# A change to a kernel

A Trainium2 kernel in raw Bass. Each change is traced through the code before it is run; then its result is given, and at the end why.

## The inputs

From the reference program:

~~~python
kernel_name = 'mk_decoder_postln_d1_seqx_r8_e1b203'
~~~

The reference program's inputs, by name, type and shape:

~~~text
x: float32 [1, 1024, 128]
ctx_1024: float32 [1, 6404, 128]
mask_SxS2_ik0: int32 [1024, 6404]
L0_attn_Wq: float32 [128, 128]
L0_attn_bq: float32 [128]
L0_attn_Wk: float32 [128, 8]
L0_attn_bk: float32 [8]
L0_attn_Wv: float32 [128, 8]
L0_attn_bv: float32 [8]
L0_attn_Wo: float32 [128, 128]
L0_attn_bo: float32 [128]
L0_xattn_Wq: float32 [128, 128]
L0_xattn_bq: float32 [128]
L0_xattn_Wk: float32 [128, 128]
L0_xattn_bk: float32 [128]
L0_xattn_Wv: float32 [128, 128]
L0_xattn_bv: float32 [128]
L0_xattn_Wo: float32 [128, 128]
L0_xattn_bo: float32 [128]
L0_ffn_router_w: float32 [8, 128]
L0_ffn_router_b: float32 [8]
L0_ffn_expert_w: float32 [8, 128, 128]
L0_ffn_expert_b: float32 [8, 128]
~~~

## The kernel

This version passes the check below. Parts that the changes do not touch are left out, as marked.

~~~python
from contextlib import ExitStack
from functools import partial
import concourse.bass as bass
from concourse import mybir
F32 = mybir.dt.float32
BF16 = mybir.dt.bfloat16
I32 = mybir.dt.int32
U8 = mybir.dt.uint8
ALU = mybir.AluOpType
ACT = mybir.ActivationFunctionType
AX = mybir.AxisListType
ds = bass.ds
P = 128
D = 128
Q = 1024
QT = Q // P
HEADS = 16
DH = D // HEADS
GH = 2
NG = HEADS // GH
KEYS = 6404
PAIR = 256
NP = -(-KEYS // PAIR)
KPAD = NP * PAIR
FRONT = KPAD - KEYS
NB = KPAD // P
SELF_PAIRS = Q // PAIR
MIN_PAIRS = 3
SPLIT = 3
SROWS = SPLIT * SPLIT * DH
PEN = SROWS
MAXROW = SROWS + 1
KR = MAXROW + SPLIT
CH = GH * PAIR // P
NBANK = GH * QT * PAIR // 512
E = 8
EPS = 1e-5
SCALE = float(DH) ** -0.5
PENALTY = -(2.0 ** 100)
VW = DH + 1
def decoder_layer(nc, t, out):
    ctx = ExitStack()
    with ctx:
        def sb(name, shape, dt=F32):
            return ctx.enter_context(nc.sbuf_tensor(name, shape, dt))
        def ps(name, shape):
            return ctx.enter_context(nc.psum_tensor(name, shape, F32))
        def sem(name):
            return ctx.enter_context(nc.semaphore(name))
        def dram(name, shape, dt):
            return nc.dram_tensor(name, shape, dt, kind="Internal").ap()
# ... lines 52 to 54 left out
        wq_x, wk_x, wv_x, wo_x = (sb(n, [P, D]) for n in ("wq_x", "wk_x", "wv_x", "wo_x"))
        wk_s, wv_s = sb("wk_s", [P, DH]), sb("wv_s", [P, DH])
        bq_s, bq_x, bk_x = sb("bq_s", [P, 1]), sb("bq_x", [P, 1]), sb("bk_x", [P, 1])
# ... lines 58 to 60 left out
        bo = sb("bo", [P, D])
        ident = sb("ident", [P, P])
        penI = sb("penI", [P, P], BF16)
        ones = sb("ones", [P, P], BF16)
        zrow = sb("zrow", [P, 512], BF16)
        Qs = sb("Qs", [P, HEADS, Q], BF16)
        Kself = sb("Kself", [P, Q], BF16)
        Kx = sb("Kx", [P, 3, GH, KPAD], BF16)
        prob = sb("prob", [P, CH, Q])
        Vs = sb("Vs", [P, Q // P, VW])
        Vx = sb("Vx", [P, NB, HEADS, VW])
        vst = sb("vst", [P, 2, GH, VW])
        real = sb("real", [P, NB])
        ctxs = sb("ctxs", [P, PAIR])
        kf = sb("kf", [P, PAIR])
        kr = sb("kr", [P, PAIR])
        vf = sb("vf", [P, 2, D])
        kp = sb("kp", [P, SPLIT, PAIR], BF16)
        gint = sb("gint", [P, QT, PAIR], I32)
        grow = sb("grow", [P, QT, PAIR], BF16)
        gcol = sb("gcol", [P, QT, PAIR], BF16)
        mx = sb("mx", [P, 2, GH * QT])
        mxt = sb("mxt", [P, GH * QT])
# ... lines 84 to 88 left out
        attn = sb("attn", [P, QT, D])
        cnt = sb("cnt", [P, NB])
        lp = sb("lp", [P, 2 * NB], BF16)
        sm = sb("sm", [P, 2, NP])
        down = sb("down", [P, NP])
        steer = sb("steer", [1, 4], I32)
        sc1 = sb("sc1", [P, 8])
        penr = sb("penr", [NB, P], BF16)
# ... lines 97 to 115 left out
        acc = Kx[:, 2, 1, :]
# ... lines 117 to 122 left out
        ST = [ps(f"ST{n}", [P, Q]) for n in range(2)]
        SR_BANK = (0, 1, 2, 0, 1, 2, 0, 1)
        SR_BACK = (2, 2, 4, 3, 3, 3, 3, 3)
        SR = [ps(f"SR{n}", [P, 512]) for n in range(2)]
        O = ps("O", [P, 512])
        M = ps("M", [P, 512])
        SR.append(M)
        sems = {n_: sem(n_) for n_ in (
            "in_x in_r bo_added in_w cst0 cst q_out k_out k_in krow s_k_ready s_k_ev s_k_parts s_v_ready vs_ones vs_made "
            "mask_in0 mask_in1 mask_used mask_added mask_counts counted flags flag_sums steered pen_made "
            "ctx_in x_k_ready x_k_ev x_k_parts kd_out x_v_ready vf_made vx_made kx_in0 kx_in1 kx_in2 "
            "v_staged grow_in grow_ready grow_free gcol_in gcol_ready gcol_free dve_chain "
            "passed we_in logits shifted router_exp coef coefT coefT_copied y_all y_bias f_sum f_res f_stats f_var f_std "
            "out_done stored").split()}
        for a_ in "sx":
            for n_ in ("q_ready q_parts q_in0 q_in row_ready row_free mx mx_turned mx_copied mx_chain mx_parts "
                       "max_in0 max_in1 col_ready exp pv o_copied o_turned rden normed aT aT_copied y res "
                       "stats var std x xT xT_copied").split():
                sems[f"{a_}_{n_}"] = sem(f"{a_}_{n_}")
        def S(name):
            return sems[name]
        block = ctx.enter_context(nc.Block())
        def kstack(a, g, rows, hh, start, size):
            if a == "s":
                return Kself[0:rows, ds(start, size)]
            return Kx[0:rows, g % 3, hh, ds(start, size)]
        def loop(eng, start, end):
            if isinstance(end, int):
                yield from range(start, end)
            else:
                with eng.Fori(start, end) as i:
                    yield i
        def at(eng, value):
            return value if isinstance(value, int) else eng.snap(value)
        def wait_count(eng, semaphore, value):
            eng.wait_ge(semaphore, value)
            eng.sem_inc(S("passed"), 1)
        def pe_attention(pe, a, n, n1, general):
            rows_r = SROWS if a == "s" else SROWS + 1
            def row_bank(g, U, i, j):
                pe.wait_ge(S(a + "_row_free"), U * NBANK + (j + 3 - SR_BACK[j]))
                hh = j // (NBANK // GH)
                for r in range(2):
                    qt = 2 * (j % (NBANK // GH)) + r
                    o = SR[SR_BANK[j]][:, r * PAIR:(r + 1) * PAIR]
                    mm = nc.tensor.matmul(o, Qs[0:rows_r, GH * g + hh, qt * P:(qt + 1) * P],
                                          kstack(a, g, rows_r, hh, i * PAIR, PAIR),
                                          start=True, stop=not general, skip_group_check=True)
                    if general:
                        mm = nc.tensor.matmul(o, penI[:, :], grow[:, qt, :], start=False, stop=True,
                                              skip_group_check=True)
                mm.then_inc(S(a + "_row_ready"), 1)
            def row_begin(U):
                if general:
                    pe.wait_ge(S("grow_ready"), U + 1)
            def row_end():
                if general:
                    pe.drain().then_inc(S("grow_free"), 1)
# ... lines 181 to 199 left out
            def values(T, i, b, back=0):
                pe.wait_ge(S(a + "_exp"), T * CH + (GH * b + GH + 2 - CH * back))
                if a == "x":
                    pe.wait_ge(S("v_staged"), T * 2 + (b + 1 - 2 * back))
                for hh in range(GH):
                    for half in range(2):
                        r = 32 * (2 * hh + half)
                        v = Vs[:, 2 * i + b, :] if a == "s" else vst[:, b, hh, :]
                        mm = nc.tensor.matmul(O[r:r + VW, :], v,
                                              prob[:, GH * b + hh, half * 512:(half + 1) * 512],
                                              start=False, stop=False, skip_group_check=True)
                mm.then_inc(S(a + "_pv"), 1)
            def clear_o(g):
                if g:
                    pe.wait_ge(S(a + "_o_copied"), g)
                nc.tensor.matmul(O[:, :], zrow[:, 0:P], zrow[:, :], start=True, stop=False,
                                 skip_group_check=True)
            def max_turn(g):
                pe.wait_ge(S(a + "_mx"), n1 * (g + 1))
                if g:
                    pe.wait_ge(S(a + "_mx_copied"), g)
                if g >= 2:
                    pe.wait_ge(S(a + "_normed"), g - 1)
                nc.tensor.transpose(M[0:GH * QT, 0:P], mx[:, g % 2, :], ident[:, :]) \
                    .then_inc(S(a + "_mx_turned"), 1)
            def o_turn(g):
                pe.wait_ge(S(a + "_o_copied"), g + 1)
                pe.wait_ge(S(a + "_mx_copied"), min(g + 2, NG))
                if g:
                    pe.wait_ge(S(a + "_normed"), g)
                for t_ in range(4):
                    mm = nc.tensor.transpose(M[:, t_ * P:(t_ + 1) * P], osb[:, t_ * P:(t_ + 1) * P],
                                             ident[:, :])
                mm.then_inc(S(a + "_o_turned"), 1)
            def loaded(g):
                if g == 1:
                    pe.wait_ge(S(a + "_q_in"), 16 * 9)
                if a == "x":
                    pe.wait_ge(S(f"kx_in{g % 3}"), n * (4 * 16 * (g // 3 + 1)))
# ... lines 239 to 256 left out
            def step(g, T, i, rg, ri, first=False, last=False):
                U = at(pe, T + n + 1) if rg < NG else None
                def rows(j):
                    if rg < NG:
                        row_bank(rg, U, ri, j)
                def before():
                    if not (first and g == 0):
                        values(T, (i - 1) % n if a == "s" else None, 1, back=1)
                if rg < NG:
                    row_begin(U)
                rows(0)
                if first:
                    rows(1), before(), rows(2)
                    pe.wait_ge(S(f"{a}_max_in{g % 2}"), 16 * SPLIT * (g // 2 + 1))
                    column(g, T, i, 0), rows(3), column(g, T, i, 1)
                else:
                    column(g, T, i, 0), rows(1)
                    if last and g + 1 < NG:
                        max_turn(g + 1)
                    before()
                    if last and g + 1 < NG:
                        pe.wait_ge(S(a + "_mx_copied"), g + 2)
                    elif g:
                        pe.wait_ge(S(a + "_normed"), g)
                    rows(2), column(g, T, i, 1), rows(3)
                rows(4), column(g, T, i, 2), rows(5)
                if first:
                    clear_o(g)
                values(T, i, 0), rows(6), column(g, T, i, 3), rows(7)
                if rg < NG:
                    row_end()
                if first and g:
                    if rg < NG:
                        pe.wait_ge(S(a + "_row_free"), U * NBANK + NBANK)
                    o_turn(g - 1)
            for g in range(NG):
                T0 = at(pe, n * g)
                step(g, T0, 0, g + 1, 1, first=True)
                for i in loop(pe, 1, n1):
                    step(g, at(pe, T0 + i), i, g + 1, i + 1)
                if g + 2 < NG:
                    loaded(g + 2)
                step(g, at(pe, T0 + n1), n1, g + 2, 0, last=True)
            values(at(pe, n * NG), n1 if a == "s" else None, 1, back=1)
            o_turn(NG - 1)
        def act_attention(act, a, n):
            def step(T):
                for c in range(CH):
                    act.wait_ge(S(a + "_col_ready"), T * CH + (c + 1))
                    if c % GH == 0:
                        act.wait_ge(S(a + "_pv"), T * 2 + (c // GH + 1))
                    nc.scalar.activation(prob[:, c, :], ST[c % 2][:, :], ACT.Exp).then_inc(S(a + "_exp"), 1)
            def copy_o(g):
                act.wait_ge(S(a + "_pv"), n * (2 * (g + 1)) + 2)
                if g:
                    act.wait_ge(S(a + "_o_turned"), g)
                nc.scalar.copy(osb[:, :], O[:, :]).then_inc(S(a + "_o_copied"), 1)
            for g in range(NG):
                T0 = at(act, n * g)
                if g:
                    copy_o(g - 1)
                step(T0)
                with act.Fori(1, n) as i:
                    step(at(act, T0 + i))
            copy_o(NG - 1)
        def dve_attention(dve, a, n, n1):
            parts = [0]
            def row_max(g, U, j, first):
                dve.wait_ge(S(a + "_row_ready"), U * NBANK + (j + 1))
                o = mx[:, g % 2, 2 * j:2 * j + 2] if first else mxt[:, 2 * j:2 * j + 2]
                nc.vector.tensor_reduce(o, SR[SR_BANK[j]][:, :].rearrange("p (r k) -> p r k", r=2), AX.X,
                                        ALU.max).then_inc(S(a + "_row_free"), 1)
            def row_later(g, U, updates):
                for j in range(NBANK):
                    row_max(g, U, j, False)
                dve.wait_ge(S(a + "_row_free"), U * NBANK + (NBANK + 2))
                nc.vector.tensor_tensor(mx[:, g % 2, :], mx[:, g % 2, :], mxt[:, :], ALU.max) \
                    .then_inc(S(a + "_mx"), 1)
                (dve.wait_ge if a == "s" else partial(wait_count, dve))(S(a + "_mx"), updates)
            def split_max(g):
                def chain(ins):
                    parts[0] += 1
                    ins.then_inc(S(a + "_mx_chain"), 1)
                    dve.wait_ge(S(a + "_mx_chain"), parts[0])
                dve.wait_ge(S(a + "_mx_turned"), g + 1)
                if g:
                    dve.wait_ge(S(f"{a}_max_in{(g - 1) % 2}"), 16 * SPLIT * ((g - 1) // 2 + 1))
                nc.vector.tensor_scalar(negm[:, :], M[0:GH * QT, 0:P], -1.0, None, ALU.mult) \
                    .then_inc(S(a + "_mx_copied"), 1)
                dve.wait_ge(S(a + "_mx_copied"), g + 1)
                chain(nc.vector.tensor_copy(mxp[:, 0, :], negm[:, :]))
                chain(nc.vector.tensor_tensor(negr[:, :], negm[:, :], mxp[:, 0, :], ALU.subtract))
                chain(nc.vector.tensor_copy(mxp[:, 1, :], negr[:, :]))
                chain(nc.vector.tensor_tensor(negm[:, :], negr[:, :], mxp[:, 1, :], ALU.subtract))
                nc.vector.tensor_copy(mxp[:, 2, :], negm[:, :]).then_inc(S(a + "_mx_parts"), 1)
                dve.wait_ge(S(a + "_mx_parts"), g + 1)
            def normalise(g):
                dve.wait_ge(S(a + "_o_turned"), g + 1)
                o = M[:, :].rearrange("p (t h f r) -> p t h f r", t=4, h=GH, f=2)
                nc.vector.reciprocal(rden[:, :, :], M[:, :].rearrange("p (t s r) -> p t s r", t=4, s=4)
                                     [:, :, :, DH]).then_inc(S(a + "_rden"), 1)
                dve.wait_ge(S(a + "_rden"), g + 1)
                rd = rden[:, :, :].rearrange("p t (h f) -> p t h f", h=GH)
                for hh in range(GH):
                    for half in range(2):
                        h0 = (GH * g + hh) * DH
                        ins = nc.vector.tensor_tensor(
                            attn[:, 4 * half:4 * half + 4, h0:h0 + DH], o[:, :, hh, half, 0:DH],
                            rd[:, :, hh, half].unsqueeze(2).to_broadcast([P, 4, DH]), ALU.mult)
                ins.then_inc(S(a + "_normed"), 1)
# ... lines 367 to 375 left out
            for g in range(NG):
                T0 = at(dve, n * g)
                done = at(dve, n1 * (g + 1))
                if g + 1 < NG:
                    row_later(g + 1, at(dve, T0 + n + 1), done + 1)
                if g:
                    normalise(g - 1)
                if g + 1 < NG:
                    for i in loop(dve, 1, n1):
                        row_later(g + 1, at(dve, T0 + n + 1 + i), done + 1 + i)
                    U = at(dve, T0 + n + n)
                    for j in range(NBANK):
                        if g + 2 < NG:
                            row_max(g + 2, U, j, True)
                        if j == 1:
                            split_max(g + 1)
            normalise(NG - 1)
        def sp_max_rows(sp, a, g):
            sp.wait_ge(S(a + "_mx_parts"), g + 1)
            for k in range(SPLIT):
                sp.dma_start(Qs[MAXROW + k:MAXROW + k + 1, GH * g:GH * (g + 1), :]
                             .rearrange("o h (t f) -> o (h t) f", f=P),
                             mxp[:, k, :]).then_inc(S(f"{a}_max_in{g % 2}"), 16)
        def split3(e, src, rest, parts, chain):
            chain(e.tensor_copy(parts[0], src))
            chain(e.tensor_tensor(rest, src, parts[0], ALU.subtract))
            chain(e.tensor_copy(parts[1], rest))
            chain(e.tensor_tensor(src, rest, parts[1], ALU.subtract))
            chain(e.tensor_copy(parts[2], src))
        def chainer(eng, name):
            n_ = [0]
            def chain(ins):
                n_[0] += 1
                ins.then_inc(S(name), 1)
                eng.wait_ge(S(name), n_[0])
            return chain
        @block.sync
        def _(sp):
            def load(dst, src, name):
                sp.dma_start(dst, src).then_inc(S(name), 16)
# ... lines 416 to 420 left out
            for h in range(2):
                load(Kself[PEN:PEN + 1, h * 512:(h + 1) * 512], zrow[0:1, :], "krow")
            def stack_q(a, beside=None):
                base = {"s": 0, "x": 1}[a]
                for k in range(SPLIT):
                    sp.wait_ge(S(a + "_q_parts"), 2 * k + 1)
                    load(qd[k], qp[:, k, :], "q_out")
                if beside:
                    beside()
                sp.wait_ge(S("q_out"), 48 * (base + 1))
                for name, h0, h1 in (("_q_in0", 0, GH), ("_q_in", GH, HEADS)):
                    for k in range(SPLIT):
                        for b in range(SPLIT):
                            r = (k * SPLIT + b) * DH
                            load(Qs[r:r + DH, h0:h1, :],
                                 qd[k].rearrange("(h d) q -> d h q", d=DH)[:, h0:h1, :], a + name)
                    if name == "_q_in0" and a == "s":
                        sp.wait_ge(S("k_out"), 48)
                        for k in range(SPLIT):
                            load(Kself[k * SPLIT * DH:(k + 1) * SPLIT * DH, :], ksd[:, :], "k_in")
            def k_out():
                sp.wait_ge(S("s_k_parts"), 5)
                for b in range(SPLIT):
                    load(ksd[b * DH:(b + 1) * DH, :], kp8[b], "k_out")
# ... lines 445 to 454 left out
            for k in range(SPLIT):
                load(tail[1 + k, :].rearrange("(a b) -> a b", a=NB), ones[0:NB, :], "krow")
            sp.wait_ge(S("bo_added"), 1)
            load(bo[:, :], t["bo_x"].rearrange("(o f) -> o f", o=1).to_broadcast([P, D]), "in_w")
            for g in range(NG):
                sp_max_rows(sp, "s", g)
            sp.wait_ge(S("steered"), 1)
            p0 = sp.snap(sp.value_load(steer[0:1, 0:1], min_val=0, max_val=NP - MIN_PAIRS))
            n = sp.snap(sp.value_load(steer[0:1, 1:2], min_val=MIN_PAIRS, max_val=NP))
            sp.wait_ge(S("pen_made"), 1)
            load(tail[0, :].rearrange("(a b) -> a b", a=NB), penr[:, :], "krow")
            n1 = sp.snap(sp.value_load(steer[0:1, 3:4], min_val=MIN_PAIRS - 1, max_val=NP - 1))
            def k_parts_out(i):
                wait_count(sp, S("x_k_parts"), i * 5 + 5)
                for b in range(SPLIT):
                    sp.dma_start(kd[:, b * DH:(b + 1) * DH, ds(i * PAIR, PAIR)], kp[:, b, :]) \
                        .then_inc(S("kd_out"), 16)
            sp.dma_start(ctxs[:, :], t["ctxT"][:, ds(p0 * PAIR, PAIR)]).then_inc(S("ctx_in"), 16)
            with sp.Fori(0, n1) as i:
                p = sp.snap(nc.s_assert_within(p0 + i + 1, 0, NP - 1))
                wait_count(sp, S("x_v_ready"), i + 1)
                sp.dma_start(ctxs[:, :], t["ctxT"][:, ds(p * PAIR, PAIR)]).then_inc(S("ctx_in"), 16)
                k_parts_out(i)
            k_parts_out(n1)
            wait_count(sp, S("kd_out"), n * 48)
            sp.wait_ge(S("krow"), 16 * (3 + SPLIT + 1))
            def load_k(g):
                if g >= 3:
                    wait_count(sp, S("x_pv"), n * (2 * (g - 2)) + 2)
                with sp.Fori(0, n) as i:
                    p = sp.snap(nc.s_assert_within(p0 + i, 0, NP - 1))
                    for k in range(SPLIT):
                        sp.dma_start(Kx[k * SPLIT * DH:(k + 1) * SPLIT * DH, g % 3, :, ds(i * PAIR, PAIR)],
                                     kd[GH * g:GH * (g + 1), :, ds(i * PAIR, PAIR)].rearrange("h r k -> r h k")) \
                            .then_inc(S(f"kx_in{g % 3}"), 16)
                    sp.dma_start(Kx[PEN:KR, g % 3, :, ds(i * PAIR, PAIR)],
                                 tail[:, ds(p * PAIR, PAIR)].rearrange("r (o k) -> r o k", o=1)
                                 .to_broadcast([1 + SPLIT, GH, PAIR])) \
                        .then_inc(S(f"kx_in{g % 3}"), 16)
            sp.wait_ge(S("counted"), 1)
            for g in range(3):
                load_k(g)
            stack_q("x")
            for g in range(NG):
                sp_max_rows(sp, "x", g)
                if g >= 1 and g + 2 < NG:
                    load_k(g + 2)
            sp.wait_ge(S("x_normed"), NG)
            load(we, t["we"].rearrange("d (e o) -> d e o", e=E), "we_in")
            for q in range(QT):
# ... lines 505 to 508 left out
        def _(pool):
            g_ = nc.gpsimd
            g_.memset(ident[:, :], 0.0).then_inc(S("cst0"), 1)
            g_.memset(penI[:, :], 0.0).then_inc(S("cst0"), 1)
            g_.memset(real[:, :], 1.0).then_inc(S("cst0"), 1)
# ... lines 514 to 518 left out
            g_.affine_select(out=real[:, :], in_=real[:, :], compare_op=ALU.is_ge, fill=0.0, base=-FRONT,
                             pattern=[[P, NB]], channel_multiplier=1).then_inc(S("cst"), 1)
            g_.memset(ones[:, :], 1.0).then_inc(S("cst"), 1)
            g_.memset(zrow[:, :], 0.0).then_inc(S("cst"), 1)
            g_.memset(eps[:, :], EPS).then_inc(S("cst"), 1)
            half = KPAD // 4
            def load_mask(q):
                if q >= 2:
                    pool.wait_ge(S("mask_used"), 4 * (q - 1))
                pool.dma_start(maskI[q % 2], t["mask"][q * P:(q + 1) * P, :]).then_inc(S(f"mask_in{q % 2}"), 16)
# ... lines 529 to 532 left out
            for q in range(QT):
# ... lines 534 to 544 left out
                if q + 2 < QT:
                    load_mask(q + 2)
            g_.tensor_copy(acc[:, :], acc8).then_inc(S("mask_counts"), 1)
            pool.wait_ge(S("steered"), 1)
            n = pool.snap(pool.value_load(steer[0:1, 1:2], min_val=MIN_PAIRS, max_val=NP))
            n1 = pool.snap(pool.value_load(steer[0:1, 3:4], min_val=MIN_PAIRS - 1, max_val=NP - 1))
            general = pool.snap(pool.value_load(steer[0:1, 2:3], min_val=0, max_val=1))
            def stage_v(g, T, i, b):
                wait_count(pool, S("x_pv"), T * 2 + (b + 1))
                g_.tensor_copy(vst[:, b, :, :], Vx[:, ds(i * 2 + b, 1), GH * g:GH * (g + 1), :]
                               .rearrange("p o h d -> p (o h) d")).then_inc(S("v_staged"), 1)
            def gen_fetch(dst, view, U, i):
                wait_count(pool, S(view + "_free"), U + 1)
                pool.dma_start(gint[:, :, :], t["mask"].rearrange("(t p) k -> p t k", p=P)
                               [:, :, ds(i * PAIR, PAIR)]).then_inc(S(view + "_in"), 16)
                wait_count(pool, S(view + "_in"), U * 16 + 16)
                g_.tensor_scalar(dst[:, :, :], gint[:, :, :], 0.0, None, ALU.is_equal) \
                    .then_inc(S(view + "_ready"), 1)
                wait_count(pool, S(view + "_ready"), U + 1)
            def stream(gen):
# ... lines 565 to 570 left out
                def step(g, T, i, gr, ir):
                    if gen:
                        gen_fetch(gcol, "gcol", T, i)
                        if gr < NG:
                            gen_fetch(grow, "grow", pool.snap(T + n + 1), ir)
                    stage_v(g, T, i, 0)
                    stage_v(g, T, i, 1)
                for g in range(NG):
# ... lines 579 to 581 left out
                    step(g, pool.snap(T0 + n1), n1, g + 2, 0)
            wait_count(pool, S("vx_made"), n * 4)
            with pool.If(general == 1):
                stream(True)
            with pool.Else():
                stream(False)
        def layer_norm(dve, a, chain):
            dve.wait_ge(S(a + "_res"), QT)
            for q in range(QT):
                nc.vector.bn_stats(stat[:, q, :], x[:, q, :]).then_inc(S(a + "_stats"), 1)
            for q in range(QT):
                dve.wait_ge(S(a + "_stats"), q + 1)
                nc.vector.bn_aggr(mv[:, q, :], stat[:, q, :]).then_inc(S(a + "_var"), 1)
            dve.wait_ge(S(a + "_std"), 1)
            chain(nc.vector.reciprocal(rstd[:, :], rstd[:, :]))
        @block.vector
        def _(dve):
# ... lines 599 to 602 left out
            def scaled_q(a, bq):
                dve.wait_ge(S(a + "_q_ready"), 1)
                dve.wait_ge(S("in_x" if a == "s" else "in_w"), 16 * (7 if a == "s" else 13))
                ch(v.tensor_scalar(qf, ST[0][:, :], bq[:, 0:1], SCALE, ALU.add, ALU.mult))
                n_ = [0]
                def c2(ins):
                    n_[0] += 1
                    ins.then_inc(S(a + "_q_parts"), 1)
                    dve.wait_ge(S(a + "_q_parts"), n_[0])
                split3(v, qf, qr, [qp[:, b, :] for b in range(SPLIT)], c2)
            scaled_q("s", bq_s)
            dve.wait_ge(S("s_k_ready"), 1)
            v.tensor_scalar(kf8, ST[1][0:DH, :], bk_s[:, 0:1], None, ALU.add).then_inc(S("s_k_ev"), 1)
            dve.wait_ge(S("s_k_ev"), 1)
            split3(v, kf8, kr8, [kp8[b] for b in range(SPLIT)], chainer(dve, "s_k_parts"))
            dve.wait_ge(S("s_v_ready"), 1)
            dve.wait_ge(S("vs_ones"), 1)
            v.tensor_tensor(Vs[:, :, 0:DH], M[:, 0:QT * DH].rearrange("p (b d) -> p b d", d=DH),
                            bv_s[:, :].unsqueeze(1).to_broadcast([P, QT, DH]), ALU.add) \
                .then_inc(S("vs_made"), 1)
            dve.wait_ge(S("in_r"), 32)
            add_bo = lambda: v.tensor_tensor(x[:, :, :], x[:, :, :], bo[:, :].unsqueeze(1)
                                             .to_broadcast([P, QT, D]), ALU.add)
            add_bo().then_inc(S("bo_added"), 1)
            dve.wait_ge(S("bo_added"), 1)
            dve_attention(dve, "s", SELF_PAIRS, SELF_PAIRS - 1)
            def project_out(a):
                dve.wait_ge(S(a + "_aT"), 1)
                v.tensor_copy(aT, ST[0][:, :]).then_inc(S(a + "_aT_copied"), 1)
                for h in range(2):
                    dve.wait_ge(S(a + "_y"), h + 1)
                    w = slice(4 * h, 4 * h + 4)
                    v.tensor_tensor(x[:, w, :], x[:, w, :], ST[1][:, h * 512:(h + 1) * 512]
                                    .rearrange("p (t d) -> p t d", d=D), ALU.add).then_inc(S(a + "_res"), 4)
                layer_norm(dve, a, ch)
                for q in range(QT):
                    v.tensor_scalar(x[:, q, :], x[:, q, :], mv[:, q, 0:1], rstd[:, q:q + 1],
                                    ALU.subtract, ALU.mult).then_inc(S(a + "_x"), 1)
                dve.wait_ge(S(a + "_xT"), 1)
                v.tensor_copy(xT[:, :], ST[0][:, :]).then_inc(S(a + "_xT_copied"), 1)
            dve.wait_ge(S("counted"), 1)
            ch(v.tensor_copy(cnt[:, :], M[:, 0:NB]))
            ch(v.tensor_scalar(lp[:, 0:NB], cnt[:, :], float(Q), None, ALU.is_lt))
            v.scalar_tensor_tensor(out=lp[:, NB:2 * NB], in0=cnt[:, :], scalar=0.0, in1=lp[:, 0:NB],
                                   op0=ALU.is_gt, op1=ALU.mult).then_inc(S("flags"), 1)
            dve.wait_ge(S("flag_sums"), 1)
            ch(v.tensor_reduce(sm[:, 0, :], M[:, 64:64 + NB].rearrange("p (k b) -> p k b", b=2), AX.X, ALU.max))
            ch(v.tensor_reduce(sc1[:, 1:2], M[:, 64 + NB:64 + 2 * NB], AX.X, ALU.max))
            ch(v.tensor_scalar(sm[:, 0, :], sm[:, 0, :], 0.0, None, ALU.is_gt))
            dve.wait_ge(S("in_w"), 16 * 13)
            ch(v.tensor_tensor(sm[:, 1, :], sm[:, 0, :], down[:, :], ALU.mult))
            ch(v.tensor_reduce(sc1[:, 2:3], sm[:, 1, :], AX.X, ALU.max))
            ch(v.tensor_scalar(sc1[:, 3:4], sc1[:, 2:3], 0.0, None, ALU.is_equal))
            ch(v.tensor_scalar(sc1[:, 4:5], sc1[:, 1:2], 0.0, None, ALU.is_gt))
            ch(v.tensor_tensor(sc1[:, 5:6], sc1[:, 3:4], sc1[:, 4:5], ALU.max))
            ch(v.tensor_scalar(sc1[:, 6:7], sc1[:, 5:6], float(NP), None, ALU.mult))
            ch(v.tensor_tensor(sc1[:, 6:7], sc1[:, 6:7], sc1[:, 2:3], ALU.max))
            ch(v.tensor_scalar(sc1[:, 6:7], sc1[:, 6:7], float(MIN_PAIRS), None, ALU.max))
            ch(v.tensor_scalar(sc1[:, 7:8], sc1[:, 6:7], -1.0, float(NP), ALU.mult, ALU.add))
            ch(v.tensor_copy(steer[0:1, 0:1], sc1[0:1, 7:8]))
            ch(v.tensor_copy(steer[0:1, 1:2], sc1[0:1, 6:7]))
            ch(v.tensor_scalar(steer[0:1, 3:4], sc1[0:1, 6:7], -1.0, None, ALU.add))
            v.tensor_copy(steer[0:1, 2:3], sc1[0:1, 5:6]).then_inc(S("steered"), 1)
            ch(v.tensor_scalar(sc1[:, 0:1], sc1[:, 5:6], -PENALTY, PENALTY, ALU.mult, ALU.add))
            v.tensor_scalar(penr[:, :], M[0:NB, 192:192 + P], float(Q), sc1[0:NB, 0:1], ALU.is_equal,
                            ALU.mult).then_inc(S("pen_made"), 1)
            dve.wait_ge(S("pen_made"), 1)
            n = dve.snap(dve.value_load(steer[0:1, 1:2], min_val=MIN_PAIRS, max_val=NP))
            n1 = dve.snap(dve.value_load(steer[0:1, 3:4], min_val=MIN_PAIRS - 1, max_val=NP - 1))
            p0 = dve.snap(dve.value_load(steer[0:1, 0:1], min_val=0, max_val=NP - MIN_PAIRS))
            with dve.Fori(0, n) as i:
                dve.wait_ge(S("x_k_ready"), i + 1)
                v.tensor_scalar(kf[:, :], ST[0][:, 0:PAIR], bk_x[:, 0:1], None, ALU.add).then_inc(S("x_k_ev"), 1)
                dve.wait_ge(S("x_v_ready"), i + 1)
                for b in range(2):
                    blk = dve.snap(nc.s_assert_within((p0 + i) * 2 + b, 0, NB - 1))
                    dst = Vx[:, ds(i * 2 + b, 1), :, :].rearrange("p o h d -> p (o h) d")
                    v.tensor_tensor(vf[:, b, :], ST[1][:, b * D:(b + 1) * D], bv_x[:, :], ALU.add) \
                        .then_inc(S("vf_made"), 1)
                    dve.wait_ge(S("vf_made"), i * 2 + (b + 1))
                    v.tensor_scalar(dst[:, :, 0:DH], vf[:, b, :].rearrange("p (h d) -> p h d", d=DH),
                                    real[:, ds(blk, 1)], None, ALU.mult).then_inc(S("vx_made"), 1)
                    v.tensor_copy(dst[:, :, DH:DH + 1], real[:, ds(blk, 1)].unsqueeze(1)
                                  .to_broadcast([P, HEADS, 1])).then_inc(S("vx_made"), 1)
                c5 = dve.snap(i * 5)
                k_ = [0]
                def part(ins):
                    k_[0] += 1
                    ins.then_inc(S("x_k_parts"), 1)
                    wait_count(dve, S("x_k_parts"), c5 + k_[0])
                wait_count(dve, S("x_k_ev"), i + 1)
                wait_count(dve, S("kd_out"), i * 48)
                split3(v, kf[:, :], kr[:, :], [kp[:, b, :] for b in range(SPLIT)], part)
                dve.wait_ge(S("vx_made"), i * 4 + 4)
            project_out("s")
            scaled_q("x", bq_x)
            dve.wait_ge(S("in_w"), 16 * 13)
            ch(add_bo())
            dve_attention(dve, "x", n, n1)
            project_out("x")
            dve.wait_ge(S("logits"), 1)
            L = M[:, 0:QT * E].rearrange("p (t e) -> p t e", e=E)
            def bc(a):
                return a.unsqueeze(2).to_broadcast([P, QT, E])
            ch(v.tensor_tensor(lg[:, 0], L, br[:, :].unsqueeze(1).to_broadcast([P, QT, E]), ALU.add))
            ch(v.tensor_reduce(rsm[:, 0, :], lg[:, 0], AX.X, ALU.max))
            ch(v.tensor_tensor(lg[:, 1], lg[:, 0], bc(rsm[:, 0, :]), ALU.subtract))
            v.tensor_tensor(lg[:, 3], lg[:, 0], bc(rsm[:, 0, :]), ALU.is_equal).then_inc(S("shifted"), 1)
            dve.wait_ge(S("shifted"), 1)
            ch(v.tensor_tensor(lg[:, 3], lg[:, 3], down[:, NP - E:NP].unsqueeze(1).to_broadcast([P, QT, E]), ALU.mult))
# ... lines 713 to 716 left out
            ch(v.reciprocal(rsm[:, 3, :], rsm[:, 2, :]))
            v.tensor_tensor(lg[:, 5], lg[:, 4], bc(rsm[:, 3, :]), ALU.mult).then_inc(S("coef"), 1)
            for h in range(2):
                dve.wait_ge(S("y_bias"), h + 1)
# ... lines 721 to 724 left out
            for u in range(0, 2 * QT, 2):
                dve.wait_ge(S("y_all"), u + 2)
                for e in range(E // 2):
                    for r in range(2):
# ... lines 729 to 732 left out
                        v.scalar_tensor_tensor(
                            out=x[:, q, :], in0=ST[(u // 2) % 2][:, r * 512 + e * D:r * 512 + (e + 1) * D],
                            scalar=lg[:, 5, q, col:col + 1], in1=x[:, q, :],
                            op0=ALU.mult, op1=ALU.add).then_inc(S("f_sum"), 1)
                        done += 1
            dve.wait_ge(S("f_sum"), done)
            dve.sem_inc(S("f_res"), QT)
            layer_norm(dve, "f", ch)
            for q in range(QT):
                v.tensor_scalar(attn[:, q, :], x[:, q, :], mv[:, q, 0:1], rstd[:, q:q + 1],
                                ALU.subtract, ALU.mult).then_inc(S("out_done"), 1)
        @block.scalar
        def _(act):
            def std(a):
                act.wait_ge(S(a + "_var"), QT)
                act.wait_ge(S("cst"), 7)
                nc.scalar.activation(rstd[:, :], mv[:, :, 1], ACT.Sqrt, bias=eps[:, 0:1]).then_inc(S(a + "_std"), 1)
            act.dma_start(wq_s[:, :], t["wq_s"]).then_inc(S("in_x"), 16)
            act.dma_start(wk_s[:, :], t["wk_s"]).then_inc(S("in_x"), 16)
            act.dma_start(wv_s[:, :], t["wv_s"]).then_inc(S("in_x"), 16)
            act.dma_start(bq_s[:, :], t["bq_s"].rearrange("(p o) -> p o", o=1)).then_inc(S("in_x"), 16)
            act.dma_start(bk_s[:, :], t["bk_s"].rearrange("(p o) -> p o", o=1)).then_inc(S("in_x"), 16)
            act.dma_start(bv_s[:, :], t["bv_s"].rearrange("(o f) -> o f", o=1).to_broadcast([P, DH])) \
                .then_inc(S("in_x"), 16)
            act.preload_act_table(ACT.Exp)
            act.sem_inc(S("s_exp"), 2)
            act_attention(act, "s", SELF_PAIRS)
            std("s")
            act.wait_ge(S("steered"), 1)
            n = act.snap(act.value_load(steer[0:1, 1:2], min_val=MIN_PAIRS, max_val=NP))
            act.preload_act_table(ACT.Exp)
            act.sem_inc(S("x_exp"), 2)
            act_attention(act, "x", n)
            std("x")
            act.wait_ge(S("shifted"), 1)
            nc.scalar.activation(lg[:, 2], lg[:, 1], ACT.Exp).then_inc(S("router_exp"), 1)
            act.wait_ge(S("coefT"), 1)
            for h in range(2):
                nc.scalar.copy(coefT[:, h * 512:(h + 1) * 512], SR[h][0:E, :]).then_inc(S("coefT_copied"), 1)
            std("f")
        @block.tensor
        def _(pe):
            mmul = nc.tensor.matmul
            pe.wait_ge(S("in_x"), 16 * 7)
            def project_q(a, w):
                for h in range(2):
                    mm = mmul(ST[0][:, h * 512:(h + 1) * 512], w[:, :], xT[:, h * 512:(h + 1) * 512],
                              start=True, stop=True)
                mm.then_inc(S(a + "_q_ready"), 1)
            project_q("s", wq_s)
            for h in range(2):
                mm = mmul(ST[1][0:DH, h * 512:(h + 1) * 512], wk_s[:, :], xT[:, h * 512:(h + 1) * 512],
                          start=True, stop=True)
            mm.then_inc(S("s_k_ready"), 1)
            for b in range(Q // P):
                mm = mmul(M[:, b * DH:(b + 1) * DH], xT[:, b * P:(b + 1) * P], wv_s[:, :], start=True, stop=True)
            mm.then_inc(S("s_v_ready"), 1)
            pe.wait_ge(S("cst"), 7)
            pe.wait_ge(S("vs_made"), 1)
            pe.wait_ge(S("krow"), 16 * 3)
            pe.wait_ge(S("s_q_in0"), 16 * 9)
            pe.wait_ge(S("k_in"), 16 * 3)
            pe.wait_ge(S("s_k_ev"), 1)
            pe.wait_ge(S("s_q_parts"), 5)
            pe.sem_inc(S("s_pv"), 2)
            pe_attention(pe, "s", SELF_PAIRS, SELF_PAIRS - 1, False)
            pe.wait_ge(S("s_normed"), NG)
            pe.wait_ge(S("mask_counts"), 1)
            for j in range(NB):
                mm = mmul(M[:, j:j + 1], acc[:, j * P:(j + 1) * P], ones[:, 0:1], start=True, stop=True)
            mm.then_inc(S("counted"), 1)
            pe.wait_ge(S("flags"), 1)
            mmul(M[:, 64:64 + 2 * NB], ones[:, :], lp[:, :], start=True, stop=True)
            nc.tensor.transpose(M[0:NB, 192:192 + P], cnt[:, :], ident[:, :]).then_inc(S("flag_sums"), 1)
            pe.wait_ge(S("steered"), 1)
            n = pe.snap(pe.value_load(steer[0:1, 1:2], min_val=MIN_PAIRS, max_val=NP))
            n1 = pe.snap(pe.value_load(steer[0:1, 3:4], min_val=MIN_PAIRS - 1, max_val=NP - 1))
            general = pe.snap(pe.value_load(steer[0:1, 2:3], min_val=0, max_val=1))
            pe.wait_ge(S("in_w"), 16 * 13)
            with pe.Fori(0, n) as i:
                pe.wait_ge(S("ctx_in"), i * 16 + 16)
                pe.wait_ge(S("vx_made"), i * 4)
                mmul(ST[0][:, 0:PAIR], wk_x[:, :], ctxs[:, :], start=True, stop=True).then_inc(S("x_k_ready"), 1)
                for b in range(2):
                    mm = mmul(ST[1][:, b * D:(b + 1) * D], ctxs[:, b * P:(b + 1) * P], wv_x[:, :],
                              start=True, stop=True)
                mm.then_inc(S("x_v_ready"), 1)
            def project_out(a, w):
                pe.wait_ge(S(a + "_normed"), NG)
                if a == "s":
                    pe.wait_ge(S("vx_made"), n * 4)
                for q in range(QT):
                    mm = nc.tensor.transpose(ST[0][:, q * P:(q + 1) * P], attn[:, q, :], ident[:, :])
                mm.then_inc(S(a + "_aT"), 1)
                pe.wait_ge(S(a + "_aT_copied"), 1)
                for q in range(QT):
                    mm = mmul(ST[1][:, q * D:(q + 1) * D], aT[:, q * P:(q + 1) * P], w[:, :], start=True, stop=True)
                    if q % 4 == 3:
                        mm.then_inc(S(a + "_y"), 1)
                pe.wait_ge(S(a + "_x"), QT)
                for q in range(QT):
                    mm = nc.tensor.transpose(ST[0][:, q * P:(q + 1) * P], x[:, q, :], ident[:, :])
                mm.then_inc(S(a + "_xT"), 1)
                pe.wait_ge(S(a + "_xT_copied"), 1)
# ... lines 837 to 869 left out
def kernel(**inputs):
# ... lines 871 to 889 left out
    for name, v in laid.items():
        v = np.ascontiguousarray(v)
        arrays["in_" + name] = v
        t[name] = nc.dram_tensor("in_" + name, v.shape, mybir.dt.from_np(v.dtype), kind="ExternalInput").ap()
    out = nc.dram_tensor("out_0", (Q, D), F32, kind="ExternalOutput").ap()
# ... lines 895 to 898 left out
~~~

## The check

Each version is built for the chip and then run in the instruction-level simulator with its race detector on. The run must end, and the outputs must be finite and agree with the reference within bounds. A version can fail by a data race, a semaphore race, a deadlock, NaN or inf, wrong values, a read of memory that it has not written, or a refusal by the build. The simulator fills memory that was never written with NaN and refuses most reads of bytes that still belong to an earlier tile.

## Change 1, to the kernel above

~~~diff
--- before.py
+++ after.py
@@ -71,6 +71,7 @@
         Vx = sb("Vx", [P, NB, HEADS, VW])
         vst = sb("vst", [P, 2, GH, VW])
         real = sb("real", [P, NB])
+        ctxn = sb("ctxn", [P, PAIR])
         ctxs = sb("ctxs", [P, PAIR])
         kf = sb("kf", [P, PAIR])
         kr = sb("kr", [P, PAIR])
@@ -130,7 +131,7 @@
         sems = {n_: sem(n_) for n_ in (
             "in_x in_r bo_added in_w cst0 cst q_out k_out k_in krow s_k_ready s_k_ev s_k_parts s_v_ready vs_ones vs_made "
             "mask_in0 mask_in1 mask_used mask_added mask_counts counted flags flag_sums steered pen_made "
-            "ctx_in x_k_ready x_k_ev x_k_parts kd_out x_v_ready vf_made vx_made kx_in0 kx_in1 kx_in2 "
+            "ctx_in ctx_moved x_k_ready x_k_ev x_k_parts kd_out x_v_ready vf_made vx_made kx_in0 kx_in1 kx_in2 "
             "v_staged grow_in grow_ready grow_free gcol_in gcol_ready gcol_free dve_chain "
             "passed we_in logits shifted router_exp coef coefT coefT_copied y_all y_bias f_sum f_res f_stats f_var f_std "
             "out_done stored").split()}
@@ -157,7 +158,7 @@
         def wait_count(eng, semaphore, value):
             eng.wait_ge(semaphore, value)
             eng.sem_inc(S("passed"), 1)
-        def pe_attention(pe, a, n, n1, general):
+        def pe_attention(pe, a, n, n1, general, beside=None):
             rows_r = SROWS if a == "s" else SROWS + 1
             def row_bank(g, U, i, j):
                 pe.wait_ge(S(a + "_row_free"), U * NBANK + (j + 3 - SR_BACK[j]))
@@ -225,6 +226,8 @@
             def o_turn(g):
                 pe.wait_ge(S(a + "_o_copied"), g + 1)
                 pe.wait_ge(S(a + "_mx_copied"), min(g + 2, NG))
+                if a == "s" and g == NG - 1:
+                    pe.wait_ge(S("pen_made"), 1)
                 if g:
                     pe.wait_ge(S(a + "_normed"), g)
                 for t_ in range(4):
@@ -294,6 +297,8 @@
                 step(g, T0, 0, g + 1, 1, first=True)
                 for i in loop(pe, 1, n1):
                     step(g, at(pe, T0 + i), i, g + 1, i + 1)
+                    if beside and g == NG - 1:
+                        beside[i]()
                 if g + 2 < NG:
                     loaded(g + 2)
                 step(g, at(pe, T0 + n1), n1, g + 2, 0, last=True)
@@ -319,7 +324,7 @@
                 with act.Fori(1, n) as i:
                     step(at(act, T0 + i))
             copy_o(NG - 1)
-        def dve_attention(dve, a, n, n1):
+        def dve_attention(dve, a, n, n1, beside=None):
             parts = [0]
             def row_max(g, U, j, first):
                 dve.wait_ge(S(a + "_row_ready"), U * NBANK + (j + 1))
@@ -389,6 +394,8 @@
                             row_max(g + 2, U, j, True)
                         if j == 1:
                             split_max(g + 1)
+            if beside:
+                beside()
             normalise(NG - 1)
         def sp_max_rows(sp, a, g):
             sp.wait_ge(S(a + "_mx_parts"), g + 1)
@@ -469,11 +476,11 @@
                 for b in range(SPLIT):
                     sp.dma_start(kd[:, b * DH:(b + 1) * DH, ds(i * PAIR, PAIR)], kp[:, b, :]) \
                         .then_inc(S("kd_out"), 16)
-            sp.dma_start(ctxs[:, :], t["ctxT"][:, ds(p0 * PAIR, PAIR)]).then_inc(S("ctx_in"), 16)
+            sp.dma_start(ctxn[:, :], t["ctxT"][:, ds(p0 * PAIR, PAIR)]).then_inc(S("ctx_in"), 16)
             with sp.Fori(0, n1) as i:
                 p = sp.snap(nc.s_assert_within(p0 + i + 1, 0, NP - 1))
-                wait_count(sp, S("x_v_ready"), i + 1)
-                sp.dma_start(ctxs[:, :], t["ctxT"][:, ds(p * PAIR, PAIR)]).then_inc(S("ctx_in"), 16)
+                wait_count(sp, S("ctx_moved"), i + 1)
+                sp.dma_start(ctxn[:, :], t["ctxT"][:, ds(p * PAIR, PAIR)]).then_inc(S("ctx_in"), 16)
                 k_parts_out(i)
             k_parts_out(n1)
             wait_count(sp, S("kd_out"), n * 48)
@@ -492,9 +499,10 @@
                                  .to_broadcast([1 + SPLIT, GH, PAIR])) \
                         .then_inc(S(f"kx_in{g % 3}"), 16)
             sp.wait_ge(S("counted"), 1)
-            for g in range(3):
-                load_k(g)
+            load_k(0)
             stack_q("x")
+            load_k(1)
+            load_k(2)
             for g in range(NG):
                 sp_max_rows(sp, "x", g)
                 if g >= 1 and g + 2 < NG:
@@ -625,7 +633,34 @@
                                              .to_broadcast([P, QT, D]), ALU.add)
             add_bo().then_inc(S("bo_added"), 1)
             dve.wait_ge(S("bo_added"), 1)
-            dve_attention(dve, "s", SELF_PAIRS, SELF_PAIRS - 1)
+            def steering():
+                dve.wait_ge(S("counted"), 1)
+                ch(v.tensor_copy(cnt[:, :], M[:, 0:NB]))
+                ch(v.tensor_scalar(lp[:, 0:NB], cnt[:, :], float(Q), None, ALU.is_lt))
+                v.scalar_tensor_tensor(out=lp[:, NB:2 * NB], in0=cnt[:, :], scalar=0.0, in1=lp[:, 0:NB],
+                                       op0=ALU.is_gt, op1=ALU.mult).then_inc(S("flags"), 1)
+                dve.wait_ge(S("flag_sums"), 1)
+                ch(v.tensor_reduce(sm[:, 0, :], M[:, 64:64 + NB].rearrange("p (k b) -> p k b", b=2), AX.X, ALU.max))
+                ch(v.tensor_reduce(sc1[:, 1:2], M[:, 64 + NB:64 + 2 * NB], AX.X, ALU.max))
+                ch(v.tensor_scalar(sm[:, 0, :], sm[:, 0, :], 0.0, None, ALU.is_gt))
+                dve.wait_ge(S("in_w"), 16 * 13)
+                ch(v.tensor_tensor(sm[:, 1, :], sm[:, 0, :], down[:, :], ALU.mult))
+                ch(v.tensor_reduce(sc1[:, 2:3], sm[:, 1, :], AX.X, ALU.max))
+                ch(v.tensor_scalar(sc1[:, 3:4], sc1[:, 2:3], 0.0, None, ALU.is_equal))
+                ch(v.tensor_scalar(sc1[:, 4:5], sc1[:, 1:2], 0.0, None, ALU.is_gt))
+                ch(v.tensor_tensor(sc1[:, 5:6], sc1[:, 3:4], sc1[:, 4:5], ALU.max))
+                ch(v.tensor_scalar(sc1[:, 6:7], sc1[:, 5:6], float(NP), None, ALU.mult))
+                ch(v.tensor_tensor(sc1[:, 6:7], sc1[:, 6:7], sc1[:, 2:3], ALU.max))
+                ch(v.tensor_scalar(sc1[:, 6:7], sc1[:, 6:7], float(MIN_PAIRS), None, ALU.max))
+                ch(v.tensor_scalar(sc1[:, 7:8], sc1[:, 6:7], -1.0, float(NP), ALU.mult, ALU.add))
+                ch(v.tensor_copy(steer[0:1, 0:1], sc1[0:1, 7:8]))
+                ch(v.tensor_copy(steer[0:1, 1:2], sc1[0:1, 6:7]))
+                ch(v.tensor_scalar(steer[0:1, 3:4], sc1[0:1, 6:7], -1.0, None, ALU.add))
+                v.tensor_copy(steer[0:1, 2:3], sc1[0:1, 5:6]).then_inc(S("steered"), 1)
+                ch(v.tensor_scalar(sc1[:, 0:1], sc1[:, 5:6], -PENALTY, PENALTY, ALU.mult, ALU.add))
+                v.tensor_scalar(penr[:, :], M[0:NB, 192:192 + P], float(Q), sc1[0:NB, 0:1], ALU.is_equal,
+                                ALU.mult).then_inc(S("pen_made"), 1)
+            dve_attention(dve, "s", SELF_PAIRS, SELF_PAIRS - 1, steering)
             def project_out(a):
                 dve.wait_ge(S(a + "_aT"), 1)
                 v.tensor_copy(aT, ST[0][:, :]).then_inc(S(a + "_aT_copied"), 1)
@@ -640,39 +675,11 @@
                                     ALU.subtract, ALU.mult).then_inc(S(a + "_x"), 1)
                 dve.wait_ge(S(a + "_xT"), 1)
                 v.tensor_copy(xT[:, :], ST[0][:, :]).then_inc(S(a + "_xT_copied"), 1)
-            dve.wait_ge(S("counted"), 1)
-            ch(v.tensor_copy(cnt[:, :], M[:, 0:NB]))
-            ch(v.tensor_scalar(lp[:, 0:NB], cnt[:, :], float(Q), None, ALU.is_lt))
-            v.scalar_tensor_tensor(out=lp[:, NB:2 * NB], in0=cnt[:, :], scalar=0.0, in1=lp[:, 0:NB],
-                                   op0=ALU.is_gt, op1=ALU.mult).then_inc(S("flags"), 1)
-            dve.wait_ge(S("flag_sums"), 1)
-            ch(v.tensor_reduce(sm[:, 0, :], M[:, 64:64 + NB].rearrange("p (k b) -> p k b", b=2), AX.X, ALU.max))
-            ch(v.tensor_reduce(sc1[:, 1:2], M[:, 64 + NB:64 + 2 * NB], AX.X, ALU.max))
-            ch(v.tensor_scalar(sm[:, 0, :], sm[:, 0, :], 0.0, None, ALU.is_gt))
-            dve.wait_ge(S("in_w"), 16 * 13)
-            ch(v.tensor_tensor(sm[:, 1, :], sm[:, 0, :], down[:, :], ALU.mult))
-            ch(v.tensor_reduce(sc1[:, 2:3], sm[:, 1, :], AX.X, ALU.max))
-            ch(v.tensor_scalar(sc1[:, 3:4], sc1[:, 2:3], 0.0, None, ALU.is_equal))
-            ch(v.tensor_scalar(sc1[:, 4:5], sc1[:, 1:2], 0.0, None, ALU.is_gt))
-            ch(v.tensor_tensor(sc1[:, 5:6], sc1[:, 3:4], sc1[:, 4:5], ALU.max))
-            ch(v.tensor_scalar(sc1[:, 6:7], sc1[:, 5:6], float(NP), None, ALU.mult))
-            ch(v.tensor_tensor(sc1[:, 6:7], sc1[:, 6:7], sc1[:, 2:3], ALU.max))
-            ch(v.tensor_scalar(sc1[:, 6:7], sc1[:, 6:7], float(MIN_PAIRS), None, ALU.max))
-            ch(v.tensor_scalar(sc1[:, 7:8], sc1[:, 6:7], -1.0, float(NP), ALU.mult, ALU.add))
-            ch(v.tensor_copy(steer[0:1, 0:1], sc1[0:1, 7:8]))
-            ch(v.tensor_copy(steer[0:1, 1:2], sc1[0:1, 6:7]))
-            ch(v.tensor_scalar(steer[0:1, 3:4], sc1[0:1, 6:7], -1.0, None, ALU.add))
-            v.tensor_copy(steer[0:1, 2:3], sc1[0:1, 5:6]).then_inc(S("steered"), 1)
-            ch(v.tensor_scalar(sc1[:, 0:1], sc1[:, 5:6], -PENALTY, PENALTY, ALU.mult, ALU.add))
-            v.tensor_scalar(penr[:, :], M[0:NB, 192:192 + P], float(Q), sc1[0:NB, 0:1], ALU.is_equal,
-                            ALU.mult).then_inc(S("pen_made"), 1)
             dve.wait_ge(S("pen_made"), 1)
             n = dve.snap(dve.value_load(steer[0:1, 1:2], min_val=MIN_PAIRS, max_val=NP))
             n1 = dve.snap(dve.value_load(steer[0:1, 3:4], min_val=MIN_PAIRS - 1, max_val=NP - 1))
             p0 = dve.snap(dve.value_load(steer[0:1, 0:1], min_val=0, max_val=NP - MIN_PAIRS))
             with dve.Fori(0, n) as i:
-                dve.wait_ge(S("x_k_ready"), i + 1)
-                v.tensor_scalar(kf[:, :], ST[0][:, 0:PAIR], bk_x[:, 0:1], None, ALU.add).then_inc(S("x_k_ev"), 1)
                 dve.wait_ge(S("x_v_ready"), i + 1)
                 for b in range(2):
                     blk = dve.snap(nc.s_assert_within((p0 + i) * 2 + b, 0, NB - 1))
@@ -757,9 +764,18 @@
             act.preload_act_table(ACT.Exp)
             act.sem_inc(S("s_exp"), 2)
             act_attention(act, "s", SELF_PAIRS)
-            std("s")
+            act.wait_ge(S("in_w"), 16 * 13)
             act.wait_ge(S("steered"), 1)
             n = act.snap(act.value_load(steer[0:1, 1:2], min_val=MIN_PAIRS, max_val=NP))
+            with act.Fori(0, n) as i:
+                act.wait_ge(S("ctx_in"), i * 16 + 16)
+                act.wait_ge(S("x_v_ready"), i)
+                nc.scalar.copy(ctxs[:, :], ctxn[:, :]).then_inc(S("ctx_moved"), 1)
+                act.wait_ge(S("x_k_ready"), i + 1)
+                act.wait_ge(S("x_k_parts"), i * 5)
+                nc.scalar.activation(kf[:, :], ST[0][:, 0:PAIR], ACT.Identity, bias=bk_x[:, 0:1]) \
+                    .then_inc(S("x_k_ev"), 1)
+            std("s")
             act.preload_act_table(ACT.Exp)
             act.sem_inc(S("x_exp"), 2)
             act_attention(act, "x", n)
@@ -795,24 +811,27 @@
             pe.wait_ge(S("s_k_ev"), 1)
             pe.wait_ge(S("s_q_parts"), 5)
             pe.sem_inc(S("s_pv"), 2)
-            pe_attention(pe, "s", SELF_PAIRS, SELF_PAIRS - 1, False)
-            pe.wait_ge(S("s_normed"), NG)
-            pe.wait_ge(S("mask_counts"), 1)
-            for j in range(NB):
-                mm = mmul(M[:, j:j + 1], acc[:, j * P:(j + 1) * P], ones[:, 0:1], start=True, stop=True)
-            mm.then_inc(S("counted"), 1)
-            pe.wait_ge(S("flags"), 1)
-            mmul(M[:, 64:64 + 2 * NB], ones[:, :], lp[:, :], start=True, stop=True)
-            nc.tensor.transpose(M[0:NB, 192:192 + P], cnt[:, :], ident[:, :]).then_inc(S("flag_sums"), 1)
+            def count_dead():
+                pe.wait_ge(S("s_normed"), NG - 1)
+                pe.wait_ge(S("mask_counts"), 1)
+                for j in range(NB):
+                    mm = mmul(M[:, j:j + 1], acc[:, j * P:(j + 1) * P], ones[:, 0:1], start=True, stop=True)
+                mm.then_inc(S("counted"), 1)
+            def sum_flags():
+                pe.wait_ge(S("flags"), 1)
+                mmul(M[:, 64:64 + 2 * NB], ones[:, :], lp[:, :], start=True, stop=True)
+                nc.tensor.transpose(M[0:NB, 192:192 + P], cnt[:, :], ident[:, :]).then_inc(S("flag_sums"), 1)
+            pe_attention(pe, "s", SELF_PAIRS, SELF_PAIRS - 1, False, {1: count_dead, 2: sum_flags})
             pe.wait_ge(S("steered"), 1)
             n = pe.snap(pe.value_load(steer[0:1, 1:2], min_val=MIN_PAIRS, max_val=NP))
             n1 = pe.snap(pe.value_load(steer[0:1, 3:4], min_val=MIN_PAIRS - 1, max_val=NP - 1))
             general = pe.snap(pe.value_load(steer[0:1, 2:3], min_val=0, max_val=1))
             pe.wait_ge(S("in_w"), 16 * 13)
             with pe.Fori(0, n) as i:
-                pe.wait_ge(S("ctx_in"), i * 16 + 16)
+                pe.wait_ge(S("ctx_moved"), i + 1)
+                pe.wait_ge(S("x_k_ev"), i)
+                mmul(ST[0][:, 0:PAIR], wk_x[:, :], ctxs[:, :], start=True, stop=True).then_inc(S("x_k_ready"), 1)
                 pe.wait_ge(S("vx_made"), i * 4)
-                mmul(ST[0][:, 0:PAIR], wk_x[:, :], ctxs[:, :], start=True, stop=True).then_inc(S("x_k_ready"), 1)
                 for b in range(2):
                     mm = mmul(ST[1][:, b * D:(b + 1) * D], ctxs[:, b * P:(b + 1) * P], wv_x[:, :],
                               start=True, stop=True)
~~~

### Trace

1. Diff inventory, in order.
 - New SBUF tensor `ctxn` [128,256] F32; new semaphore `ctx_moved`.
 - `pe_attention` takes `beside`. `o_turn(7)` of "s" also waits `pen_made`. In group 7, `beside[i]()` follows middle step i.
 - `dve_attention` takes `beside`, called before `normalise(7)`.
 - SP loads context into `ctxn` and paces on `ctx_moved`. `load_k(1)` and `load_k(2)` move after `stack_q("x")`.
 - The steering block of DVE becomes `steering()`, run inside self attention (bank M, `cnt`, `lp`, `sm`, `sc1`, `steer`, `penr`).
 - DVE's pair loop loses its wait on `x_k_ready` and the write of `kf`.
 - ACT gains a pair loop: copy `ctxn` to `ctxs`, then ST[0][:,0:256] plus `bk_x` into `kf`. `std("s")` follows it.
 - PE: counting and flag sums become callbacks. The pair loop waits `ctx_moved` and `x_k_ev`, and the `vx_made` wait moves below the K matmul.

2. Do the callbacks run exactly once each? For "s", n=4 and n1=3, so `loop(pe, 1, n1)` gives the integers 1 and 2, the keys of the dictionary. With g=7, `rg`=8, so no row matmul writes M in these steps. "x" passes no dictionary, and `if beside and ...` stops there.

3. Is M free when `count_dead` writes it? `o_turn(6)` runs at the end of step 0 of group 7; DVE's `normalise(6)` reads M and raises `s_normed` to 7. `count_dead` waits `s_normed` >= NG-1 = 7. The earlier max transposition was copied out before `s_mx_copied` 8, which `o_turn(6)` awaits. M and O are different banks, and by the Trainium skill's PSUM page a `start` matmul clears bits only in its own bank, so the open sum in O survives.

4. Can steering deadlock? DVE runs `normalise(6)`, then waits `counted`, which PE raises after step 1. DVE raises `flags`; PE's step 2 callback waits it and raises `flag_sums`. DVE reaches `pen_made`; PE's `o_turn(7)` waits that before overwriting M; DVE then runs `normalise(7)`. No wait points backwards. `mask_counts` comes from Pool, whose mask lines are partly left out. Its printed waits name mask semaphores only.

5. Reads of M in steering: `cnt` is copied through `ch` before `flags`; the two reductions go through `ch`; `penr` reads M[0:52,192:320] and raises `pen_made` on completion. Each is ordered before the next PE write into M by `flags` or `pen_made`. `steer` element 2 raises `steered` after the other three writes were awaited, so all loaders see complete values.

6. Context buffers, i=0: SP loads `ctxn`, `ctx_in`=16. ACT waits 16 and `x_v_ready`>=0, copies to `ctxs`, `ctx_moved`=1. SP awaits 1 before overwriting `ctxn`. PE awaits 1 before reading `ctxs`. Middle trip i=5: ACT waits `ctx_in` 96 and `x_v_ready` 5, so the matmuls of trip 4 have finished reading `ctxs`; PE awaits `ctx_moved` 6. Last trip n-1: `ctx_in` 16n, issued by SP's trip n-2. Only one load is in flight at a time. Both buffers close here.

7. `kf`: ACT awaits `x_k_parts` >= 5i before writing, so DVE's five split steps of trip i-1 are finished. DVE awaits `x_k_ev` i+1 before splitting. The bias `bk_x` is covered by ACT's `in_w` 16*13 wait. Identity is legal from PSUM to SBUF with a [128,1] bias.

8. ST at the entry of PE's pair loop: the last `values(at(pe, n * NG), ...)` waits `s_exp` at 32*4+2 = 130, the initial 2 plus all 128 exponentials, so ACT has read ST[0] and ST[1]. Inside the loop, PE waits `x_k_ev` >= i before rewriting ST[0], and `vx_made` >= 4i before rewriting ST[1]. Both protect the preceding trip.

9. What protects ST[0] after the last trip? The removed DVE instruction read ST[0] before the `vx_made` increments of its trip, so `vx_made` 4n used to cover that read. Now ACT reads it. The next writer is `project_out("s")`:
 `pe.wait_ge(S(a + "_normed"), NG)`
 `pe.wait_ge(S("vx_made"), n * 4)`
 `nc.tensor.transpose(ST[0][:, q * P:(q + 1) * P], attn[:, q, :], ident[:, :])`.
 The transposes for q=0 and q=1 cover columns 0 to 255, exactly the bytes that ACT's last activation reads.

10. Does `vx_made` 4n imply `x_k_ev` n by way of DVE? In trip n-1 DVE waits `x_v_ready` n, issues the `vf` adds and four `vx_made` instructions, and only then reaches `wait_count(dve, S("x_k_ev"), i + 1)`. When the count reaches 4n, DVE has awaited only `x_k_ev` n-1, from its earlier trip.

11. Any other path from ACT's last activation to PE? PE's loop awaits at most `x_k_ev` n-1 and `ctx_moved` n, and the n-th copy precedes that activation on ACT. `s_normed` 8 comes from `normalise(7)`, before DVE's pair loop. `x_k_parts` 5n and `kd_out` follow the activation, but no printed PE wait on them stands before the transposes. The calls of `project_out` are among the left-out lines, unchanged by the diff; the printed body carries its own guards. With n=26, PE may start once `vx_made` is 104, while `x_k_ev` may still be 25. ACT probably finishes earlier in time, as it starts on `x_k_ready`, but nothing enforces that. The Trainium skill's PSUM page states that a TensorE write and a ScalarE read on one bank and quadrant need a semaphore guard; here the same bytes are involved.

12. Remaining places. `std("s")` now follows ACT's loop; DVE needs `s_std` only after its own pair loop, so no cycle. `stack_q("x")` before `load_k(1)` depends on self projection, which needs no Kx slot; `load_k(0..2)` still follow `counted`, so `acc` in Kx slot 2 has been read. `ctxn` adds 1 KiB per partition; the SBUF total cannot be formed because some allocations are left out.

13. Weighing: buffers, steering and waits inside the loops close. One access is left unordered on every run: ACT's final read of ST[0][:,0:256] against the transposes of PE's `project_out("s")`. Values would probably come out right by timing, so the likeliest report is a data race on PSUM from the detector.

Verdict before the run: it fails with a data race (chance of passing: 9 in 100).

### Result

The version failed with a data race.

~~~text
PsumBankConflict: PSUM bank conflict (core 0): PE WRITE(ST0) and the earlier Activation READ(ST0) both use PSUM bank 0, partitions 0-31, and nothing orders them: the earlier instruction is Activation instruction #152 and engine PE is only synchronized with Activation instructions through #151.
Prior Instruction I-5390 : ACT Activation wait:S[x_k_parts]>=R[Activation_tmp_5387] out=[dt.float32@kf_set:[[256, 128], [1, 256]]] in=[dt.float32@ST0_set:[[1024, 128], [1, 256]], dt.float32@bk_x_set:[[1, 128], [1, 1]], 1, 0] func=ActivationFunctionType.Identity  update:S[x_k_ev]++1
Current Instruction I-7672 :  PE Matmult wait:S[vx_made]>=R[PE_tmp_7669] out=[dt.float32@ST0_set:[[1024, 128], [1, 128]]] in=[dt.float32@ident_set:[[128, 128], [1, 128]], dt.float32@attn_set:[[1024, 128], [1, 128]]] start_tensor_calc=True stop_tensor_calc=True is_transpose=True tile_size=(128, 128) tile_position=(0, 0) 
~~~

## Trying a fix

Steps 9 to 11 found this fault. Activation instruction #152 is the last trip's bias add reading ST0. PE's first transpose waits only `vx_made` and is synchronized through #151, the preceding copy behind `ctx_moved`. PE must also await `x_k_ev` at n before writing ST0.

~~~diff
--- before.py
+++ after.py
@@ -841,4 +841,5 @@
                 if a == "s":
                     pe.wait_ge(S("vx_made"), n * 4)
+                    pe.wait_ge(S("x_k_ev"), n)
                 for q in range(QT):
                     mm = nc.tensor.transpose(ST[0][:, q * P:(q + 1) * P], attn[:, q, :], ident[:, :])
~~~

The last activation raises `x_k_ev` to n on completion, so the transposes into ST0 come after its read. That activation needs only `x_k_ready` n and `x_k_parts` 5(n-1), both reached without `project_out`, so no cycle arises. No later increment of `x_k_ev` is printed, so the wait is not raced. What remains is a second fault hidden behind this one, in the moved `load_k` calls or in left-out lines; that risk looks small. Chance of passing: 85 in 100.

The patched version passed the check.

The run confirms the added wait and, with it, the moved `load_k` calls in the simulator; the patched version was not run on a chip. The patch cures the fault, and the wait adds no order beyond the missing one. It gives up no part of the change. The cause says that PE's transpose "waits only `vx_made`", but `pe.wait_ge(S(a + "_normed"), NG)` also stands before it; that count is reached before the pair loop and does not cover the read.

## Why change 1 failed

The rule comes from the Trainium skill's PSUM page: a TensorE write and a ScalarE read of one bank and quadrant need a semaphore guard. Before the change the read was DVE's, and the `vx_made` count guarded it, because DVE itself read ST[0] before the four increments of each trip. The page says that an overlap raises `PSUM_COLLISION` and that the reads mostly return wrong data; whether the two overlap on a chip was not run.

The trace in hindsight. The forecast before the run was right. Steps 9 to 11 decided it and hold. Recounted, 130 for `s_exp`, 104 for `vx_made` at n=26 and 52 for NB hold. Step 7's claim that `in_w` covers `bk_x` rests on left-out loads, step 4 partly on left-out Pool lines, and step 11 on the left-out `project_out` calls. The patched version passed with one added wait, which settles those doubts, and the checks of steering and the context buffers, for the simulator alone.

To carry over. When a PSUM evacuation moves from one engine to another, list each later access to that bank and quadrant by an engine other than the new reader, and check that its waits still imply that the moved read has completed. The last trip needs its own check, since a wait for at least i at the start of trip i covers only the trips before it.
